# A change to a kernel

A Trainium2 kernel in raw Bass. Each change is traced through the code before it is run; then its result is given, and at the end why.

## The inputs

From the reference program:

~~~python
kernel_name = 'mk_decoder_preln_d1_seqx_r2_84d666'
~~~

The reference program's inputs, by name, type and shape:

~~~text
x: float32 [16, 100, 512]
ctx_1024: float32 [16, 722, 512]
L0_attn_WQ: float32 [512, 2048]
L0_attn_bQ: float32 [2048]
L0_attn_WK: float32 [512, 512]
L0_attn_bK: float32 [512]
L0_attn_WV: float32 [512, 2048]
L0_attn_bV: float32 [2048]
L0_attn_WO: float32 [512, 512]
L0_attn_bO: float32 [512]
L0_attn_sink_scalars: float32 [64]
L0_attn_v_nulls: float32 [64, 32]
L0_xattn_Wq: float32 [512, 512]
L0_xattn_bq: float32 [512]
L0_xattn_Wk: float32 [512, 512]
L0_xattn_bk: float32 [512]
L0_xattn_Wv: float32 [512, 512]
L0_xattn_bv: float32 [512]
L0_xattn_Wo: float32 [512, 512]
L0_xattn_bo: float32 [512]
L0_ffn_w_freq_real: float32 [512, 512]
L0_ffn_w_freq_imag: float32 [512, 512]
L0_ffn_bias: float32 [512]
~~~

## The kernel

This version passes the check below. Parts that the changes do not touch are left out, as marked.

~~~python
from contextlib import ExitStack
import numpy as np
import concourse.bass as bass
import concourse.mybir as mybir
F32 = mybir.dt.float32
F32R = mybir.dt.float32r
ALU = mybir.AluOpType
ACT = mybir.ActivationFunctionType
AX = mybir.AxisListType
B, T, D, KV = 16, 100, 512, 722
DH, NH, NBR = 32, 16, 4
CC = D // 128
BRANCHES = [(16, 0), (128, 16), (128, 0), (256, 144)]
LIVE = [br for br, (high, low) in enumerate(BRANCHES) if low < T]
NL = len(LIVE)
# ... lines 16 to 26 left out
    def count(self, per, k):
        n = self.const * per + k
        return n if self.reg is None else self.reg * (self.factor * per) + n
# ... lines 30 to 48 left out
def split3(pe, out, ah, al, bh, bl, start, stop):
    pe.matmul(out, ah, bh, start=start, stop=False)
    pe.matmul(out, ah, bl, start=False, stop=False)
    return pe.matmul(out, al, bh, start=False, stop=stop)
def row_stats(dve, order, x, stats, mv, done):
    order.after(order.mark(dve.bn_stats(stats, x)))
    order.after(order.mark(dve.bn_aggr(mv, stats)))
    dve.tensor_scalar(mv[:, 1:2], mv[:, 1:2], LN_EPS, None, ALU.add).then_inc(done, 1)
def spectral_program(nc, A, M):
    with ExitStack() as ctx:
        sb = lambda n, s, d=F32: ctx.enter_context(nc.sbuf_tensor(n, s, d))
        sem = lambda n: ctx.enter_context(nc.semaphore(n))
# ... lines 61 to 70 left out
        def _(sp):
            for n, t in mats.items():
                sp.dma_start(t[:, :, :], A[n].rearrange("(c p) o -> p c o", p=128)).then_inc(loaded, 16)
        @block.tensor
        def _(pe):
# ... lines 76 to 88 left out
            for jt in range(CC):
# ... lines 90 to 92 left out
                for i, (l, r, c) in enumerate(steps):
# ... lines 94 to 98 left out
        def _(act):
            outs = [(t[:, kt, :], 1.0) for t, _ in terms for kt in range(CC)]
            outs += [(M[:, jt, :], 1.0 / D) for jt in range(CC)]
            for n, (out, scale) in enumerate(outs):
                act.wait_ge(product, n + 1)
                act.activation(out, acc[:, n % 2, :], ACT.Copy, scale=scale).then_inc(kept, 1)
def self_program(nc, A, x1_dram):
    NQ = NL * D
    NQK = NQ + D
    QB = NQK // D
    HEADS = NQK // DH
# ... lines 110 to 124 stand in the diff
        bv3, vn3, es3, k3, r3, cb = (sb(n, [128, CC]) for n in ("bv3", "vn3", "es3", "k3", "r3", "cb"))
        bvl = sb("bvl", [128, NL, CC])
        xin, xn, xres, x1 = (sb(n, [T, D]) for n in ("xin", "xn", "xres", "x1"))
        stats, mv, rstd = sb("stats", [T, 6]), sb("mv", [T, 2]), sb("rstd", [T, 1])
        xT = sb("xT", [128, CC, T])
        xTh, xTl = sb("xTh", [128, CC, T], F32R), sb("xTl", [128, CC, T], F32R)
        xsum, out3 = sb("xsum", [128, CC]), sb("out3", [128, CC])
        qk, rq, ss = sb("qk", [T, NQK]), sb("rq", [T, NQK]), sb("ss", [T, HEADS])
# ... lines 133 to 139 stand in the diff
        pp, pq = ps("pp", [128, 2, 512]), ps("pq", [128, 4, 512])
        pt, pw = ps("pt", [128, 512]), ps("pw", [128, 512])
        x_in, xres_in, x1_out = sem("x_in"), sem("xres_in"), sem("x1_out")
        setup_in, null_in = sem("setup_in"), sem("null_in")
        dve_order, pool_order = sem("dve_order"), sem("pool_order")
        staged = [sem(f"staged{r}") for r in range(RING)]
        hi_made, lo_made = sem("hi_made"), sem("lo_made")
# ... lines 147 to 151 left out
        qk_mm, qk_ready, sq_ready, roped = sem("qk_mm"), sem("qk_ready"), sem("sq_ready"), sem("roped")
        v_mm, v_ready = sem("v_mm"), sem("v_ready")
        hT_mm, hT_hi, hT_lo = sem("hT_mm"), sem("hT_hi"), sem("hT_lo")
# ... lines 155 to 161 stand in the diff
            (ident[:, :], A["ident"]), (cos[:, :], A["cos"]), (sin[:, :], A["sin"]),
            (bias_qk[:, 0:NQ], A["bQ"][0:1, 0:NQ].broadcast_to((T, NQ))),
            (bias_qk[:, NQ:NQK], A["bK"][0:1, :].broadcast_to((T, D))),
            (bias_o[:, :], A["bO"][0:1, :].broadcast_to((T, D))),
            (bv3[:, :], A["bV_cols"][:, NL * CC:]),
            (vn3[:, :], A["v_nulls_cols"][:, NL * CC:]),
            (es3[:, :], A["sinks_cols"][:, NL * CC:]),
            (sinks0, A["sinks"][0:1, 0:NL * NH]),
            (rq[0:1, 0:NQ], A["v_nulls"][0:1, 0:NQ]),
# ... lines 171 to 177 stand in the diff
            body(At(-1), cur=False, prev=False, nxt=True)
            body(At(0), cur=True, prev=False, nxt=True)
            body(At(1), cur=True, prev=True, nxt=True)
# ... lines 181 to 183 left out
            body(At(B), cur=False, prev=True, nxt=False)
        def batch_of(dram, b, n):
            i = b.const + n if b.reg is None else b.reg + (b.const + n)
# ... lines 187 to 199 stand in the diff
                    sp.dma_start(xin[:, :], batch_of(A["x"], b, 1)).then_inc(x_in, 16)
                if prev:
                    need(sp, x1_ready, b.count(1, -1))
                    sp.dma_start(xres[:, :], batch_of(A["x"], b, -1)).then_inc(xres_in, 16)
                    sp.wait_ge(x1_ready, b.count(1, 0))
                    sp.dma_start(batch_of(x1_dram, b, -1), x1[:, :]).then_inc(x1_out, 16)
            each_batch(sp, body)
            sp.wait_ge(x1_out, 16 * B)
        @block.gpsimd
        def _(pool):
            for t, a in SETUP:
                pool.dma_start(t, a).then_inc(setup_in, 16)
            pool.wait_ge(null_weights, 1)
            pool.dma_start(E[T:T + 1, :, :, :].rearrange("p h n q -> p (h n q)"),
                           E[0:1, :, :, :].rearrange("p h n q -> p (h n q)")).then_inc(null_in, 16)
            pool.wait_ge(null_values, 1)
            pool.dma_start(V[T:T + 1, :, :, :].rearrange("p h n d -> p (h n d)"),
                           V[0:1, :, :, :].rearrange("p h n d -> p (h n d)")).then_inc(null_in, 16)
# ... lines 218 to 221 left out
            def body(b, cur, prev, nxt):
# ... lines 223 to 226 left out
                if prev:
                    pool.wait_ge(xres_in, b.count(16, 0))
                    pool.tensor_tensor(xres[:, :], xres[:, :], bias_o[:, :], ALU.add).then_inc(xres_ready, 1)
                for g in range(QB + 1):
                    if cur and g < NH // 4:
                        pool.wait_ge(e_ready, b.count(NH, 4 * g + 4))
                        order.mark(pool.tensor_tensor(step[:, :], minus_half[0:1, 0:1], minus_half[0:1, 0:1], ALU.mult))
                        for br in LIVE:
                            high, low = BRANCHES[br]
                            part = E[0:T, 4 * g:4 * g + 4, br, :]
                            windows = [(-low, 1)] + ([(high - 1, -1)] if high < T else [])
                            for base, sign in windows:
# ... lines 239 to 242 left out
                                if (g, br, sign) == (NH // 4 - 1, LIVE[-1], windows[-1][1]):
# ... lines 244 to 246 left out
                    if nxt and g:
                        part = ss[:, NH * (g - 1):NH * g]
                        pool.wait_ge(ss_ready, bn.count(QB, g))
                        pool.tensor_tensor(part, part, minus_half[:, 0:NH], ALU.pow).then_inc(norm_ready, 1)
                order.finish()
# ... lines 252 to 260 stand in the diff
            act.wait_ge(sink_steps, 2)
# ... lines 262 to 267 stand in the diff
            last.then_inc(null_weights, 1)
            def body(b, cur, prev, nxt):
                bn = b.next()
                if cur:
                    need(act, pv_mm, b.count(1, 0))
                    for br in range(NL):
                        act.wait_ge(v_mm, b.count(NL, br + 1))
                        act.activation(V[0:T, :, br, 0:DH], heads(pp[0:T, v_bank(br), :], NH),
                                       ACT.Copy).then_inc(v_ready, 1)
                    for g in range(QC // 4):
                        act.wait_ge(hT_mm, b.count(QC // 4, g + 1))
                        act.activation(qkTh[:, 4 * g:4 * g + 4, :], heads(pp[:, qk_bank(g), 0:4 * T], 4),
                                       ACT.Copy).then_inc(hT_hi, 1)
                if nxt:
                    act.wait_ge(xT_mm, bn.count(1, 1))
                    act.activation(xTh[:, :, :], heads(pt[:, 0:CC * T], CC), ACT.Copy).then_inc(xT_hi, 1)
                for g in range(QB + 1):
                    if cur and g < NH // 4:
                        for h in range(4 * g, 4 * g + 4):
                            act.wait_ge(s_mm, b.count(NH, h + 1))
                            act.activation(E[0:T, h, :, :], heads(pq[0:T, h % 4, 0:NL * T], NL), ACT.Exp).then_inc(e_ready, 1)
                    if nxt and g:
                        n = g - 1
                        if n == 0:
                            need(act, hT_mm, bn.count(QC // 4, 0))
                        act.wait_ge(qk_ready, bn.count(QB, g))
                        act.activation(rq[:, D * n:D * n + D], qk[:, D * n:D * n + D], ACT.Square).then_inc(sq_ready, 1)
# ... lines 295 to 304 stand in the diff
            then(dve.memset(V[:, :, :, :], 1.0))
            for br in range(NL):
                last = dve.tensor_tensor(V[0:1, :, br, 0:DH], heads(rq[0:1, D * br:D * br + D], NH),
                                         heads(tmp[0:1, D * br:D * br + D], NH), ALU.subtract)
                if br < NL - 1:
# ... lines 310 to 312 left out
            then(dve.tensor_tensor(cb[:, :], bvl[:, 0, :], bvl[:, 1, :], ALU.add))
            then(dve.tensor_tensor(cb[:, :], cb[:, :], bvl[:, 2, :], ALU.add))
            then(dve.tensor_scalar(cb[:, :], cb[:, :], 1.0 / NBR, None, ALU.mult))
            dve.wait_ge(sink_steps, 4)
            then(dve.tensor_tensor(k3[:, :], es3[:, :], vn3[:, :], ALU.mult))
# ... lines 318 to 324 stand in the diff
            even, odd = qk3[:, :, 0:DH:2], qk3[:, :, 1:DH:2]
            first, second = rq3[:, :, 0:half], rq3[:, :, half:DH]
            t3 = heads(tmp[:, 0:HEADS * half], HEADS)
            cos3, sin3 = (t[:, :].unsqueeze(1).broadcast_to((T, HEADS, DH // 2)) for t in (cos, sin))
            def body(b, cur, prev, nxt):
# ... lines 330 to 333 left out
                if prev:
                    dve.wait_ge(cT_mm, b.count(1, 0))
                    dve.wait_ge(out3_ready, b.count(1, 0))
                    dve.tensor_tensor(ctxT[:, :, :], heads(pt[:, 0:CC * T], CC),
                                      out3[:, :].unsqueeze(2).broadcast_to((128, CC, T)), ALU.add).then_inc(cT_ready, 1)
                if nxt:
                    need(dve, xT_mm, b.count(1, 1))
                    dve.wait_ge(rstd_ready, bn.count(1, 1))
                    dve.tensor_scalar(xn[:, :], xin[:, :], mv[:, 0:1], rstd[:, :],
                                      ALU.subtract, ALU.mult).then_inc(xn_ready, 1)
                if cur:
                    for g in range(QC // 4):
                        dve.wait_ge(hT_hi, b.count(QC // 4, g + 1))
                        dve.tensor_tensor(qkTl[:, 4 * g:4 * g + 4, :], heads(pp[:, qk_bank(g), 0:4 * T], 4),
                                          qkTh[:, 4 * g:4 * g + 4, :].bitcast(F32), ALU.subtract).then_inc(hT_lo, 1)
                if prev:
# ... lines 350 to 352 left out
                    dve.tensor_tensor(x1[:, :], pw[0:T, :], xres[:, :], ALU.add).then_inc(x1_ready, 1)
                if nxt:
                    dve.wait_ge(xT_hi, bn.count(1, 1))
                    dve.tensor_copy(xT[:, :, :], heads(pt[:, 0:CC * T], CC)).then_inc(xT_copy, 1)
                    dve.wait_ge(xT_copy, bn.count(1, 1))
                    dve.tensor_tensor(xTl[:, :, :], xT[:, :, :], xTh[:, :, :].bitcast(F32), ALU.subtract).then_inc(xT_lo, 1)
                    for n in range(QB + 1):
                        if n < QB:
                            dve.wait_ge(qk_mm, bn.count(QB, n + 1))
                            dve.tensor_tensor(qk[:, D * n:D * n + D], pp[0:T, qk_bank(n), :],
                                              bias_qk[:, D * n:D * n + D], ALU.add).then_inc(qk_ready, 1)
                        if n:
                            part = ss[:, NH * (n - 1):NH * n]
                            dve.wait_ge(sq_ready, bn.count(QB, n))
# ... lines 367 to 372 left out
                    dve.tensor_reduce(xsum[:, :], xT[:, :, :], AX.X, ALU.add).then_inc(sum_ready, 1)
                    dve.wait_ge(norm_ready, bn.count(QB, QB))
# ... lines 375 to 380 left out
                    dve.tensor_tensor(second, second, t3, ALU.add).then_inc(roped, 1)
                if cur:
                    dve.wait_ge(v3_mm, b.count(1, 1))
                    then(dve.tensor_tensor(out3[:, :], pw[:, 0:CC], k3[:, :], ALU.add))
                    then(dve.tensor_tensor(out3[:, :], out3[:, :], r3[:, :], ALU.mult))
                    dve.tensor_tensor(out3[:, :], out3[:, :], cb[:, :], ALU.add).then_inc(out3_ready, 1)
                    dve.wait_ge(roped, b.count(1, 1))
                    dve.wait_ge(pv_mm, b.count(1, 1))
                    pv = pq[0:T, :, 0:PV].rearrange("p k (n d) -> p k n d", d=DH + 1)
                    then(dve.tensor_scalar(rden[:, :].rearrange("p (k n) -> p k n", k=4), pv[:, :, :, DH],
                                           float(NBR), None, ALU.mult))
                    then(dve.reciprocal(rden[:, :], rden[:, :]))
                    t4 = tmp[:, :].rearrange("p (k n d) -> p k n d", k=4, d=DH)
                    n4 = HK * NL
                    for k in range(4):
                        ins = dve.tensor_tensor(t4[:, k], pv[:, k, :, 0:DH],
                                                rden[:, n4 * k:n4 * k + n4].unsqueeze(2).broadcast_to((T, n4, DH)), ALU.mult)
                        ins.then_inc(pv_used, 1)
                    dve.wait_ge(pv_used, b.count(4, 4))
                    t5 = tmp[:, :].rearrange("p (h n d) -> p n h d", h=NH, n=NL)
                    c3 = heads(ctxr[:, :], NH)
                    then(dve.tensor_tensor(c3, t5[:, 0], t5[:, 1], ALU.add))
                    dve.tensor_tensor(c3, c3, t5[:, 2], ALU.add).then_inc(ctx_ready, 1)
                order.finish()
# ... lines 405 to 411 stand in the diff
                    if cur:
                        if br < 2:
# ... lines 414 to 422 stand in the diff
                        for c in range(CC):
                            last = pe.transpose(pt[:, T * c:T * c + T], ctxr[:, 128 * c:128 * c + 128], ident[0:T, 0:T])
                        last.then_inc(cT_mm, 1)
                if cur:
                    pe.wait_ge(roped, b.count(1, 1))
                    for g in range(QC // 4):
                        if g < 2:
                            pe.wait_ge(v_ready, b.count(NL, 2 + g))
                        else:
                            pe.wait_ge(hT_lo, b.count(QC // 4, g - 1))
                        for i in range(4):
                            last = pe.transpose(pp[:, qk_bank(g), T * i:T * i + T],
                                                rq[:, 128 * (4 * g + i):128 * (4 * g + i) + 128], ident[0:T, 0:T])
                        last.then_inc(hT_mm, 1)
                if prev:
                    pe.wait_ge(cT_ready, b.count(1, 0))
                    for c in range(CC):
                        last = pe.matmul(pw[0:T, :], ctxT[:, c, :], WO[:, c, :], start=c == 0, stop=c == CC - 1)
# ... lines 441 to 449 left out
                for n in range(QB):
                    if cur:
                        for h in range(4 * n, 4 * n + 4):
                            if h < 4:
                                need(pe, pv_used, b.count(4, 0))
                            else:
                                pe.wait_ge(e_ready, b.count(NH, h - 3))
                            rows, g = slice(DH * (h % 4), DH * (h % 4) + DH), h // 4
                            q = lambda t: t[rows, g:NL * 4:4, :]
                            k = lambda t: t[rows, NL * 4 + g, :]
                            split3(pe, heads(pq[0:T, h % 4, 0:NL * T], NL), k(qkTh), k(qkTl), q(qkTh), q(qkTl),
                                   True, True).then_inc(s_mm, 1)
                    if nxt:
# ... lines 463 to 466 left out
                        else:
                            pe.wait_ge(qk_ready, bn.count(QB, n - 1))
                        cols = slice(D * n, D * n + D)
                        for c in range(CC):
                            last = split3(pe, pp[0:T, qk_bank(n), :], xTh[:, c, :], xTl[:, c, :],
                                          WqkH[:, c, cols], WqkL[:, c, cols], c == 0, c == CC - 1)
                        last.then_inc(qk_mm, 1)
                if cur:
                    pe.wait_ge(sum_ready, b.count(1, 1))
# ... lines 476 to 491 stand in the diff
class Tile:
    REST = 4 * T - 3 * 128
    def __init__(self, i):
# ... lines 495 to 497 left out
        self.rows = 4 * self.REST if self.rest else 128
        self.dims = 128 if self.rest else 2 * DH
    def blocks(self):
        if self.rest:
            return [(DH * g, slice(self.REST * g, self.REST * (g + 1)), 3 * DH, g, slice(T - self.REST, T))
                    for g in range(4)]
        out = []
        for n in range(2):
            h = self.t + n
            lo, hi = max(128 * self.t, T * h), min(128 * self.t + 128, T * h + T)
            out.append((DH * n, slice(lo - 128 * self.t, hi - 128 * self.t), DH * h, self.g, slice(lo - T * h, hi - T * h)))
        return out
def cross_program(nc, A, M, x1_dram, out_dram):
    NT = 13
    STEPS = [[Tile(i) for i in range(NT)][2 * s:2 * s + 2] for s in range(7)]
    TILES = [t for s in STEPS for t in s]
    KC = 6
    HALF = 3 * 128
    HALVES = [(0, HALF), (HALF, KV - HALF)]
    KEY0 = [128 * k for k in range(KC - 1)] + [KV - 128]
    SPLIT = 150
    RING = 4
# ... lines 520 to 526 stand in the diff
        ps = lambda n, s: ctx.enter_context(nc.psum_tensor("ca_" + n, s, F32))
        sem = lambda n: ctx.enter_context(nc.semaphore("ca_" + n))
        chunks = lambda t, n: t.rearrange("p (c d) -> p c d", c=n)
        WkH, WkL, WvH, WvL = (sb(n, [128, CC, D], F32R) for n in ("WkH", "WkL", "WvH", "WvL"))
# ... lines 531 to 533 left out
        bq, bk, bv = (sb(n, [128, CC]) for n in ("bq", "bk", "bv"))
# ... lines 535 to 541 left out
        V = [sb(f"V{p}", [128, KC, D]) for p in range(2)]
        QH, QL = sb("QH", [128, CC, 4 * T], F32R), sb("QL", [128, CC, 4 * T], F32R)
        REST = Tile.REST
        RH, RL = (sb(n, [128, 5 * 4 * REST], F32R) for n in ("RH", "RL"))
        S = [sb(f"S{r}", [128, KV]) for r in range(RING)]
        E = [sb(f"E{r}", [128, KV]) for r in range(RING)]
        W = [sb(f"W{r}", [128, KV]) for r in range(2)]
        top = [sb(f"top{r}", [128, TOPK]) for r in range(RING)]
# ... lines 550 to 556 left out
        xT = sb("xT", [128, CC, T])
        pS, pT = ps("pS", [128, 1024]), ps("pT", [128, 1024])
        pO, pF, pX = ps("pO", [128, 512]), ps("pF", [128, 2, 512]), ps("pX", [128, 512])
# ... lines 560 to 571 left out
        q_mm, q_ready, q_hi, q_lo = sem("q_mm"), sem("q_ready"), sem("q_hi"), sem("q_lo")
# ... lines 573 to 577 left out
        SETUP = [(WqT[:, :, :], A["WqT"].rearrange("(c p) o -> p c o", p=128)),
# ... lines 579 to 601 left out
        def tiles_at(s, b, par, tiles, prev, nxt):
# ... lines 603 to 609 left out
            if s < 6:
                coming = [(b, par, t) for t in STEPS[s + 1]] if tiles else []
            else:
                coming = [(nb, np_, t) for t in STEPS[0]] if nxt else []
# ... lines 614 to 618 left out
        def slices(s, part, b, par, tiles, nxt):
            if s == 0:
                return [(b, par, n) for n in PLAN[s][part]] if tiles else []
            return [(b.next(), 1 - par, n) for n in PLAN[s][part]] if nxt else []
        block = ctx.enter_context(nc.Block())
        @block.sync
        def _(sp):
            for t, a in SETUP:
                sp.dma_start(t, a).then_inc(setup_in, 16)
            for u, (w, _, _, c) in enumerate(WSPLIT):
                sp.dma_start(E[u % 4][:, 0:D] if u < 4 else S[u % 4][:, 0:D], w[128 * c:128 * c + 128, :]).then_inc(w_in, 16)
            def load_context(b, half):
                k0, kn = HALVES[half]
                i = b.const + 1 if b.reg is None else b.reg * b.factor + (b.const + 1)
                for piece in range(2):
                    need(sp, ctx_hi, b.next().count(4, 2 * half + piece))
                    need(sp, ctx_lo, b.next().count(4, 2 * half + piece))
                    src = A["ctxT"][bass.ds(i, 1), 256 * piece:256 * piece + 256, k0:k0 + kn]
                    sp.dma_start(raw[:, :, 0:kn], src.rearrange("o (c p) k -> p (o c) k", p=128)).then_inc(ctx_in, 16)
# ... lines 638 to 647 stand in the diff
            sp.sem_inc(x2_free, 16)
            each_batch(sp, body)
            sp.wait_ge(x2_free, 16 * B + 16)
        @block.gpsimd
        def _(pool):
            for t in (QH[:, :, :], QL[:, :, :], RH[:, :], RL[:, :]):
# ... lines 654 to 657 left out
            def key_low(bn, pn, n):
                half, _, g = SLICES[n]
# ... lines 660 to 662 left out
                pool.tensor_tensor(KL[pn][:, g, k0:k0 + kn], K32[:, 0:kn],
                                   KH[pn][:, g, k0:k0 + kn].bitcast(F32), ALU.subtract).then_inc(k_lo, 1)
            def context_low(bn, piece):
                kn, cs = HALVES[piece // 2][1], slice(2 * (piece % 2), 2 * (piece % 2) + 2)
                if piece % 2 == 0:
                    need(pool, kv_mm, bn.count(NSL, 7 * (piece // 2)))
                pool.wait_ge(ctx_hi, bn.count(4, piece + 1))
                pool.tensor_tensor(cL[:, cs, 0:kn], raw[:, :, 0:kn], cH[:, cs, 0:kn].bitcast(F32),
                                   ALU.subtract).then_inc(ctx_lo, 1)
            def body(b, par, tiles, prev, nxt):
                bn, pn = b.next(), 1 - par
                for s in range(7):
                    cur, last, coming = tiles_at(s, b, par, tiles, prev, nxt)
                    for tb, tp, t in last:
                        r = ring(t, tp)
                        pool.wait_ge(f_ready, tb.count(NT, t.i + 1))
                        pool.tensor_tensor(E[r][0:t.rows, :], E[r][0:t.rows, :], S[r][0:t.rows, :],
                                           ALU.subtract).then_inc(p_ready, 1)
# ... lines 681 to 683 left out
                    if s == 3 and prev:
                        pool.wait_ge(xn2_ready, b.count(1, 0))
                        pool.tensor_tensor(x2[:, :], x2[:, :], bias_f[:, :], ALU.add).then_inc(x2f_ready, 1)
                    if s == 4 and nxt:
# ... lines 688 to 690 left out
                        pool.tensor_tensor(xb[pn][:, :], xin[:, :], bias_o[:, :], ALU.add).then_inc(xb_ready, 1)
# ... lines 692 to 699 left out
        def _(pe):
            pe.wait_ge(setup_in, 16 * len(SETUP))
# ... lines 702 to 707 left out
            def project(bn, pn, n):
# ... lines 709 to 713 left out
                for c in range(CC):
                    if kind == "K":
                        cols = slice(128 * k, 128 * k + 128)
# ... lines 717 to 727 left out
            def score(tb, tp, t):
                if t.i == 0:
                    pe.wait_ge(q_lo, tb.count(5, 5))
                if t.t == 0 or t.rest:
                    pe.wait_ge(k_lo, tb.count(8, 5 + min(t.g, 3)))
                need(pe, s_ready, tb.count(NT, t.i))
                parts = [(slice(0, 512 - SPLIT), slice(SPLIT, 512)), (slice(512 - SPLIT, KV), slice(512, KV + SPLIT))]
                for keys, cols in parts:
                    out = pS[0:t.rows, cols]
                    if t.rest:
                        for g in range(4):
                            rows = slice(t.rows * g, t.rows * g + t.rows)
                            last = split3(pe, out, RH[:, rows], RL[:, rows], KH[tp][:, g, keys], KL[tp][:, g, keys],
                                          g == 0, g == 3)
                    else:
                        rows = slice(128 * t.t, 128 * t.t + 128)
                        last = split3(pe, out, QH[:, t.g, rows], QL[:, t.g, rows],
                                      KH[tp][:, t.g, keys], KL[tp][:, t.g, keys], True, True)
                last.then_inc(s_mm, 1)
# ... lines 747 to 770 left out
            def output_T(tb, tp, t):
                pe.wait_ge(o_ready, tb.count(NT, t.i + 1))
                settle(pe)
                pe.transpose(pO[0:t.dims, 256:256 + t.rows], On[0:t.rows, 0:t.dims],
                             ident[0:t.rows, 0:t.rows]).then_inc(ot_mm, 1)
            def body(b, par, tiles, prev, nxt):
                bn = b.next()
                for s in range(7):
                    cur, last, coming = tiles_at(s, b, par, tiles, prev, nxt)
                    if s == 1 and prev:
                        pe.wait_ge(ot_ready, b.count(NT, 0))
                        for c in range(CC):
                            ins = pe.matmul(pX[0:T, :], ctxT[:, c, :], WoT[:, c, :], start=c == 0, stop=c == CC - 1)
# ... lines 784 to 787 left out
                    if s == 4 and prev:
                        pe.wait_ge(x2T_ready, b.count(1, 0))
                        for c in range(CC):
                            ins = pe.matmul(pX[0:T, :], xT[:, c, :], M[:, c, :], start=c == 0, stop=c == CC - 1)
                        ins.then_inc(f_mm, 1)
                    if coming and s < 6:
                        score(*coming[0])
                    for x in late_tile(s, b, par, tiles, prev):
                        values(*x)
                    for x in slices(s, 0, b, par, tiles, nxt):
                        project(*x)
                    if last:
# ... lines 800 to 808 stand in the diff
                        pe.wait_ge(xn1_ready, bn.count(1, 1))
# ... lines 810 to 817 stand in the diff
                        pe.wait_ge(x1T_ready, bn.count(1, 1))
                        for o in range(CC):
                            for c in range(CC):
# ... lines 821 to 827 stand in the diff
        def _(act):
            for u, (_, wh, _, c) in enumerate(WSPLIT):
                src = E[u % 4] if u < 4 else S[u % 4]
                act.wait_ge(w_in, 16 * len(WSPLIT))
                act.activation(wh[:, c, :], src[:, 0:D], ACT.Copy).then_inc(w_hi, 1)
            act.wait_ge(setup_in, 16 * len(SETUP))
            act.wait_ge(w_lo, len(WSPLIT))
            act.wait_ge(zeroed, 5)
            def context_high(bn, piece):
                kn, cs = HALVES[piece // 2][1], slice(2 * (piece % 2), 2 * (piece % 2) + 2)
                if piece % 2 == 0:
                    need(act, kv_mm, bn.count(NSL, 7 * (piece // 2)))
                act.wait_ge(ctx_in, bn.count(64, 16 * (piece + 1)))
                act.activation(cH[:, cs, 0:kn], raw[:, :, 0:kn], ACT.Copy).then_inc(ctx_hi, 1)
            def keep(bn, pn, n):
                half, kind, k = SLICES[n]
                act.wait_ge(kv_mm, bn.count(NSL, n + 1))
                if kind == "V":
                    scale = tail_keys[:, 0:1] if k == KC - 1 else 1.0
                    act.activation(V[pn][:, k, :], pF[:, n % 2, :], ACT.Copy, scale=scale).then_inc(kv_out, 1)
# ... lines 848 to 851 left out
                act.activation(K32[:, 0:kn], pF[:, n % 2, 0:kn], ACT.Identity,
                               bias=bk[:, k:k + 1]).then_inc(kv_out, 1)
                act.wait_ge(kv_out, bn.count(NSL, n + 1))
                act.activation(KH[pn][:, k, k0:k0 + kn], K32[:, 0:kn], ACT.Copy).then_inc(k_hi, 1)
# ... lines 856 to 870 left out
            def keep_scores(tb, tp, t):
                ob, oi = before(tb, t, RING)
                need(act, p_ready, ob.count(NT, oi + 1))
                act.wait_ge(s_mm, tb.count(NT, t.i + 1))
                act.activation(S[ring(t, tp)][0:t.rows, :], scores[0:t.rows, :], ACT.Copy).then_inc(s_ready, 1)
            def keep_weights_T(tb, tp, t):
                need(act, o_mm, tb.count(NT, t.i))
                act.wait_ge(pt_mm, tb.count(NT, t.i + 1))
                act.activation(PT[:, :, 0:t.rows], chunks(pT[:, 0:KC * 128], KC)[:, :, 0:t.rows],
                               ACT.Copy).then_inc(pt_ready, 1)
            def normalise(tb, tp, t):
# ... lines 882 to 885 left out
                act.activation(On[0:t.rows, 0:t.dims], pO[0:t.rows, 0:t.dims], ACT.Copy,
                               scale=rZ[0:t.rows, r:r + 1]).then_inc(o_ready, 1)
            def place_output(tb, tp, t):
                if t.i == 0:
                    need(act, y_mm, tb.count(1, 0))
                act.wait_ge(ot_mm, tb.count(NT, t.i + 1))
                for p, cols, to, g, q in t.blocks():
                    ins = act.activation(ctxT[to:to + DH, g, q], pO[p:p + DH, 256 + cols.start:256 + cols.stop], ACT.Copy)
                ins.then_inc(ot_ready, 1)
            def body(b, par, tiles, prev, nxt):
                bn, pn = b.next(), 1 - par
                for s in range(7):
                    cur, last, coming = tiles_at(s, b, par, tiles, prev, nxt)
# ... lines 899 to 906 stand in the diff
                        act.activation(chunks(RH[3 * DH:128, :], 4)[:, :, 0:REST], xT[3 * DH:128, :, T - REST:T],
                                       ACT.Copy).then_inc(q_hi, 1)
                    for x in cur:
                        exps(*x)
                    if s == 3 and prev:
                        act.wait_ge(x2T_mm, b.count(1, 0))
                        act.activation(xT[:, :, :], chunks(pX[:, 0:CC * T], CC), ACT.Copy).then_inc(x2T_ready, 1)
                    if s in (1, 4) and nxt:
                        context_high(bn, 2 * (s // 3) + 1)
                    if coming and s < 6:
                        keep_scores(*coming[0])
                    for x in late_tile(s, b, par, tiles, prev):
                        normalise(*x)
                    for x in slices(s, 0, b, par, tiles, nxt):
                        keep(*x)
                    if last:
# ... lines 923 to 945 stand in the diff
            order = Order(dve, dve_order)
            dve.wait_ge(setup_in, 16 * len(SETUP))
            dve.tensor_copy(xT[:, :, :], bv[:, :].unsqueeze(2).broadcast_to((128, CC, T))).then_inc(zeroed, 1)
            for u, (_, wh, wl, c) in enumerate(WSPLIT):
                src = E[u % 4] if u < 4 else S[u % 4]
                dve.wait_ge(w_hi, u + 1)
                dve.tensor_tensor(wl[:, c, :], src[:, 0:D], wh[:, c, :].bitcast(F32), ALU.subtract).then_inc(w_lo, 1)
            dve.wait_ge(bias_mm, 1)
            dve.tensor_tensor(bias_o[:, :], pX[0:T, :], bias_o[:, :], ALU.add).then_inc(bias_ready, 1)
            def body(b, par, tiles, prev, nxt):
                bn, pb = b.next(), b.next(-1)
# ... lines 957 to 966 stand in the diff
                        need(dve, z_ready, ob.count(NT, oi + 1))
                        dve.wait_ge(s_ready, tb.count(NT, t.i + 1))
                        settle(dve)
                        order.after(max(order.n - 2, 0))
                        n_of[t.i] = order.mark(dve.max(top[r][rows, 0:8], S[r][rows, :]))
                    for tb, tp, t in cur:
                        r, rows = ring(t, tp), slice(0, t.rows)
# ... lines 974 to 976 left out
                    for k in range(TOPK // 8):
                        for tb, tp, t in cur:
                            r, rows, w = ring(t, tp), slice(0, t.rows), W[(t.i + tp) % 2]
# ... lines 980 to 983 left out
                        for tb, tp, t in cur:
                            r, rows, w = ring(t, tp), slice(0, t.rows), W[(t.i + tp) % 2]
# ... lines 986 to 996 left out
                        if k == 0:
                            for tb, tp, t in last:
                                r, rows = ring(t, tp), slice(0, t.rows)
# ... lines 1000 to 1004 left out
                                dve.wait_ge(x_in, bn.count(16, 16))
                                row_stats(dve, order, xin[:, :], stats[:, :], mv[:, :], var1_ready)
                        if k == 1 and s == 4 and prev:
# ... lines 1008 to 1019 stand in the diff
                                              ALU.subtract).then_inc(q_lo, 1)
                        if k == 2 and s == 1 and prev:
                            dve.wait_ge(y_mm, b.count(1, 0))
                            dve.wait_ge(xb_ready, b.count(1, 0))
                            dve.wait_ge(x2_free, b.count(16, 0))
                            dve.tensor_tensor(x2[:, :], pX[0:T, :], xb[1 - par][:, :], ALU.add).then_inc(x2_ready, 1)
                            dve.wait_ge(x2_ready, b.count(1, 0))
                            settle(dve)
                        if k == 2 and s == 2 and prev:
                            need(dve, x1T_mm, b.count(1, 1) if nxt or tiles else b.count(1, 0))
                            dve.wait_ge(rstd2_ready, b.count(1, 0))
                            dve.tensor_scalar(xn[:, :], x2[:, :], mv[:, 0:1], rstd[:, :],
                                              ALU.subtract, ALU.mult).then_inc(xn2_ready, 1)
                        if k == 2 and s == 4 and nxt:
                            need(dve, x2T_mm, b.count(1, 0))
                            dve.wait_ge(rstd1_ready, bn.count(1, 1))
                            dve.tensor_scalar(xn[:, :], xin[:, :], mv[:, 0:1], rstd[:, :],
                                              ALU.subtract, ALU.mult).then_inc(xn1_ready, 1)
                order.finish()
            each_batch(dve, body)
def program(nc, A, out):
# ... lines 1041 to 1045 left out
def kernel(**inputs):
# ... lines 1047 to 1050 left out
    cols = lambda v: np.ascontiguousarray(v.reshape(-1, 128).T)
# ... lines 1052 to 1075 left out
    A = {k: nc.dram_tensor("in_" + k, v.shape, F32, kind="ExternalInput").ap() for k, v in arrays.items()}
# ... lines 1077 to 1080 left out
~~~

## The check

Each version is built for the chip and then run in the instruction-level simulator with its race detector on. The run must end, and the outputs must be finite and agree with the reference within bounds. A version can fail by a data race, a semaphore race, a deadlock, NaN or inf, wrong values, a read of memory that it has not written, or a refusal by the build. The simulator fills memory that was never written with NaN and refuses most reads of bytes that still belong to an earlier tile. The race detector takes semaphore waits and drains, with what follows from them, as order. Queue order serves between TensorE's matmuls and transposes, except in the row-tile case below; on another engine it does not order a compute instruction's write after an earlier compute instruction's read, whatever the distance. It also counts as data races, when nothing orders them, two engines on one PSUM bank and 32-partition quadrant, reads included; two matmuls from different row tiles of one tiling mode into one bank and quadrant; and two Pool instructions in which different Q7 cores both read or both write the same 16 partitions, the cores being counted from each operand's start partition. A wait on an engine's compute instruction covers its earlier compute instructions. Most reads of SBUF or PSUM bytes last written under another tensor's name are refused, padding included.

## Change 1, to the kernel above

~~~diff
--- before.py
+++ after.py
@@ -110,15 +110,16 @@
     QC = NQK // 128
     HK = 4
     PV = HK * NL * (DH + 1)
-    RING = 4
+    RING = NH * NL * T // D
+    SV = 2
     with ExitStack() as ctx:
         sb = lambda n, s, d=F32: ctx.enter_context(nc.sbuf_tensor("sa_" + n, s, d))
         ps = lambda n, s: ctx.enter_context(nc.psum_tensor("sa_" + n, s, F32))
         sem = lambda n: ctx.enter_context(nc.semaphore("sa_" + n))
         heads = lambda t, n: t.rearrange("p (h d) -> p h d", h=n)
         WqkH, WqkL = sb("WqkH", [128, CC, NQK], F32R), sb("WqkL", [128, CC, NQK], F32R)
-        Wv, WO = sb("Wv", [128, CC, NBR * D]), sb("WO", [128, CC, D])
-        stage = sb("stage", [128, RING, D])
+        WvH, WvL = sb("WvH", [128, CC, SV * D], F32R), sb("WvL", [128, CC, SV * D], F32R)
+        Wv, WO = sb("Wv", [128, CC, (NBR - SV) * D]), sb("WO", [128, CC, D])
         ident = sb("ident", [128, 128])
         cos, sin = sb("cos", [T, DH // 2]), sb("sin", [T, DH // 2])
         bias_qk, bias_o = sb("bias_qk", [T, NQK]), sb("bias_o", [T, D])
@@ -133,7 +134,7 @@
         minus_half, step = sb("minus_half", [T, HEADS]), sb("step", [1, 1])
         tmp = sb("tmp", [T, NQ])
         qkTh, qkTl = sb("qkTh", [128, QC, T], F32R), sb("qkTl", [128, QC, T], F32R)
-        E = sb("E", [T + 1, NH, NL, T])
+        E = sb("E", [128, NH, NL, T])
         V = sb("V", [T + 1, NH, NL, DH + 1])
         rden = sb("rden", [T, NH * NL])
         ctxr, ctxT = sb("ctxr", [T, D]), sb("ctxT", [128, CC, T])
@@ -155,7 +156,11 @@
         s_mm, e_ready, masked = sem("s_mm"), sem("e_ready"), sem("masked")
         pv_mm, pv_used, ctx_ready = sem("pv_mm"), sem("pv_used"), sem("ctx_ready")
         cT_mm, cT_ready, y_mm, x1_ready = sem("cT_mm"), sem("cT_ready"), sem("y_mm"), sem("x1_ready")
-        UNITS = [(c, n) for c in range(CC) for n in range(QB)]
+        piece = lambda n: slice(D * n, D * n + D)
+        UNITS = [(A["WQ"] if n < NL else A["WK"], piece(n if n < NL else 0), WqkH, WqkL, c, piece(n))
+                 for c in range(CC) for n in range(QB)]
+        UNITS += [(A["WV"], piece(n), WvH, WvL, c, piece(n)) for c in range(CC) for n in range(SV)]
+        stage = [E[:, :, :, :].rearrange("p h n q -> p (h n q)")[:, piece(u)] for u in range(RING)]
         sinks0, tanh0, exp0 = (qk[0:1, 64 * n:64 * n + NH * NL] for n in range(3))
         SETUP = [
             (WO[:, :, :], A["WO"].rearrange("(c p) o -> p c o", p=128)),
@@ -171,7 +176,7 @@
             (tmp[0:1, 0:NQ], A["bV"][0:1, 0:NQ]),
         ]
         SETUP += [(bvl[:, n, :], A["bV_cols"][:, CC * n:CC * n + CC]) for n in range(NL)]
-        SETUP += [(Wv[:, c, :], A["WV"][128 * c:128 * c + 128, :]) for c in range(CC)]
+        SETUP += [(Wv[:, c, :], A["WV"][128 * c:128 * c + 128, SV * D:]) for c in range(CC)]
         v_bank, qk_bank = (lambda br: br % 2), (lambda n: (n + 1) % 2)
         block = ctx.enter_context(nc.Block())
         def each_batch(eng, body):
@@ -187,13 +192,11 @@
             return dram[bass.ds(i, 1)].rearrange("o t d -> (o t) d")
         @block.sync
         def _(sp):
-            for u, (c, n) in enumerate(UNITS):
+            for u, (w, cols, _, _, c, _) in enumerate(UNITS):
                 if u >= RING:
                     sp.wait_ge(hi_made, u - RING + 1)
                     sp.wait_ge(lo_made, u - RING + 1)
-                rows = slice(128 * c, 128 * c + 128)
-                src = A["WQ"][rows, D * n:D * n + D] if n < NL else A["WK"][rows, :]
-                sp.dma_start(stage[:, u % RING, :], src).then_inc(staged[u % RING], 16)
+                sp.dma_start(stage[u % RING], w[128 * c:128 * c + 128, cols]).then_inc(staged[u % RING], 16)
             def body(b, cur, prev, nxt):
                 if nxt:
                     need(sp, xn_ready, b.count(1, 1))
@@ -252,9 +255,9 @@
             each_batch(pool, body)
         @block.scalar
         def _(act):
-            for u, (c, n) in enumerate(UNITS):
+            for u, (_, _, high, _, c, to) in enumerate(UNITS):
                 act.wait_ge(staged[u % RING], 16 * (u // RING + 1))
-                act.activation(WqkH[:, c, D * n:D * n + D], stage[:, u % RING, :], ACT.Copy).then_inc(hi_made, 1)
+                act.activation(high[:, c, to], stage[u % RING], ACT.Copy).then_inc(hi_made, 1)
             act.wait_ge(setup_in, 16 * len(SETUP))
             act.activation(tanh0, sinks0, ACT.Tanh).then_inc(sink_steps, 1)
             act.activation(r3[:, :], es3[:, :], ACT.Tanh).then_inc(sink_steps, 1)
@@ -262,6 +265,7 @@
             act.activation(exp0, tanh0, ACT.Exp).then_inc(sink_steps, 1)
             act.activation(es3[:, :], r3[:, :], ACT.Exp).then_inc(sink_steps, 1)
             act.wait_ge(sink_steps, 4)
+            act.wait_ge(lo_made, len(UNITS))
             for br in range(NL):
                 w = exp0[:, NH * br:NH * br + NH].unsqueeze(2).broadcast_to((1, NH, T))
                 last = act.activation(E[0:1, :, br, :], w, ACT.Copy)
@@ -295,10 +299,10 @@
             each_batch(act, body)
         @block.vector
         def _(dve):
-            for u, (c, n) in enumerate(UNITS):
+            for u, (_, _, high, low, c, to) in enumerate(UNITS):
                 dve.wait_ge(hi_made, u + 1)
-                dve.tensor_tensor(WqkL[:, c, D * n:D * n + D], stage[:, u % RING, :],
-                                  WqkH[:, c, D * n:D * n + D].bitcast(F32), ALU.subtract).then_inc(lo_made, 1)
+                dve.tensor_tensor(low[:, c, to], stage[u % RING], high[:, c, to].bitcast(F32),
+                                  ALU.subtract).then_inc(lo_made, 1)
             order = Order(dve, dve_order)
             then = lambda ins: order.after(order.mark(ins))
             dve.wait_ge(setup_in, 16 * len(SETUP))
@@ -318,7 +322,6 @@
             then(dve.scalar_tensor_tensor(k3[:, :], bv3[:, :], float(T), k3[:, :], ALU.mult, ALU.add))
             then(dve.tensor_scalar(r3[:, :], es3[:, :], float(T), float(NBR), ALU.add, ALU.mult))
             then(dve.reciprocal(r3[:, :], r3[:, :]))
-            dve.wait_ge(null_in, 32)
             order.finish()
             half = DH // 2
             qk3, rq3 = heads(qk[:, :], HEADS), heads(rq[:, :], HEADS)
@@ -405,7 +408,7 @@
             each_batch(dve, body)
         @block.tensor
         def _(pe):
-            pe.wait_ge(lo_made, len(UNITS))
+            pe.wait_ge(lo_made, CC * QB)
             def body(b, cur, prev, nxt):
                 bn = b.next()
                 for br in range(NL):
@@ -414,9 +417,15 @@
                             pe.wait_ge(qk_ready, b.count(QB, QB - br))
                         else:
                             pe.wait_ge(v_ready, b.count(NL, br - 1))
+                        if not prev and br == 0:
+                            pe.wait_ge(lo_made, len(UNITS))
                         for c in range(CC):
-                            last = pe.matmul(pp[0:T, v_bank(br), :], xT[:, c, :], Wv[:, c, D * br:D * br + D],
-                                             start=c == 0, stop=c == CC - 1)
+                            if br < SV:
+                                last = split3(pe, pp[0:T, v_bank(br), :], xTh[:, c, :], xTl[:, c, :],
+                                              WvH[:, c, piece(br)], WvL[:, c, piece(br)], c == 0, c == CC - 1)
+                            else:
+                                last = pe.matmul(pp[0:T, v_bank(br), :], xT[:, c, :], Wv[:, c, piece(br - SV)],
+                                                 start=c == 0, stop=c == CC - 1)
                         last.then_inc(v_mm, 1)
                     if br == 1 and prev:
                         pe.wait_ge(ctx_ready, b.count(1, 0))
@@ -476,16 +485,18 @@
                     need(pe, x1_ready, b.count(1, 0))
                     for o in range(CC):
                         for c in range(CC):
-                            last = pe.matmul(pw[:, o:o + 1], Wv[:, c, NQ + 128 * o:NQ + 128 * o + 128],
+                            last = pe.matmul(pw[:, o:o + 1], Wv[:, c, NQ - SV * D + 128 * o:NQ - SV * D + 128 * o + 128],
                                              xsum[:, c:c + 1], start=c == 0, stop=c == CC - 1)
                     last.then_inc(v3_mm, 1)
                 if cur:
                     pe.wait_ge(v_ready, b.count(NL, NL))
                     pe.wait_ge(masked, b.count(1, 1))
+                    if not prev:
+                        pe.wait_ge(null_in, 32)
                     for h in range(NH):
                         for br in range(NL):
                             at = ((h % HK) * NL + br) * (DH + 1)
-                            last = pe.matmul(pq[0:T, h // HK, at:at + DH + 1], E[:, h, br, :], V[:, h, br, :],
+                            last = pe.matmul(pq[0:T, h // HK, at:at + DH + 1], E[0:T + 1, h, br, :], V[:, h, br, :],
                                              start=True, stop=True)
                     last.then_inc(pv_mm, 1)
             each_batch(pe, body)
@@ -520,7 +531,7 @@
     SLICES = [(half, kind, n) for half in range(2) for kind, n in
               [("K", g) for g in range(4)] + [("V", 3 * half + k) for k in range(3)]]
     NSL = len(SLICES)
-    PLAN = [([12, 13], []), ([], [0, 1]), ([2, 3], [4]), ([5, 6], []), ([], [7, 8]), ([9], [10]), ([11], [])]
+    PLAN = [([12, 13], []), ([], [0, 1]), ([2], [3]), ([4, 5], [6]), ([], [7, 8]), ([9], [10]), ([11], [])]
     assert [n for a, b in PLAN[1:] + PLAN[:1] for n in a + b] == list(range(NSL))
     with ExitStack() as ctx:
         sb = lambda n, s, d=F32: ctx.enter_context(nc.sbuf_tensor("ca_" + n, s, d))
@@ -638,10 +649,10 @@
             def body(b, par, tiles, prev, nxt):
                 if nxt:
                     load_context(b, 0)
-                    load_context(b, 1)
                     need(sp, xn1_ready, b.count(1, 1))
                     need(sp, xb_ready, b.count(1, 1))
                     sp.dma_start(xin[:, :], batch_of(x1_dram, b, 1)).then_inc(x_in, 16)
+                    load_context(b, 1)
                 if prev:
                     sp.wait_ge(out_ready, b.count(1, 0))
                     sp.dma_start(batch_of(out_dram, b, -1), x2[:, :]).then_inc(x2_free, 16)
@@ -800,9 +811,7 @@
                         weights_T(*last[0])
                     for x in late_tile(s, b, par, tiles, prev):
                         output_T(*x)
-                    if coming and s == 6:
-                        score(*coming[0])
-                    if len(coming) > 1:
+                    if s < 6 and len(coming) > 1:
                         score(*coming[1])
                     if s == 5 and nxt:
                         need(pe, out_ready, b.count(1, 0))
@@ -810,8 +819,14 @@
                         transposed(xn, x1T_mm)
                     if last:
                         values(*last[0])
+                    if s == 6 and coming:
+                        score(*coming[0])
                     if len(last) > 1:
                         weights_T(*last[1])
+                    if s == 6 and coming:
+                        score(*coming[1])
+                    if s == 5 and last:
+                        output_T(*last[0])
                     for x in slices(s, 1, b, par, tiles, nxt):
                         project(*x)
                     if s == 5 and nxt:
@@ -821,7 +836,7 @@
                                 ins = pe.matmul(pX[:, T * o:T * o + T], WqT[:, c, 128 * o:128 * o + 128], xT[:, c, :],
                                                 start=c == 0, stop=c == CC - 1)
                         ins.then_inc(q_mm, 1)
-                    if last:
+                    if s != 5 and last:
                         output_T(*last[0])
             each_batch(pe, body)
         @block.scalar
@@ -899,8 +914,12 @@
                     for x in last:
                         exps_left(*x)
                     if s == 6 and nxt:
+                        act.wait_ge(q_mm, bn.count(1, 1))
+                        for c in range(CC):
+                            act.activation(xT[:, c, :], pX[:, T * c:T * c + T], ACT.Identity,
+                                           bias=bq[:, c:c + 1]).then_inc(q_ready, 1)
                         need(act, s_mm, b.count(NT, NT))
-                        act.wait_ge(q_ready, bn.count(1, 1))
+                        act.wait_ge(q_ready, bn.count(CC, CC))
                         for h in range(4):
                             rows = slice(DH * h, DH * h + DH)
                             act.activation(QH[rows, :, T * h:T * h + T], xT[rows, :, :], ACT.Copy).then_inc(q_hi, 1)
@@ -923,23 +942,29 @@
                         keep_weights_T(*last[0])
                     for x in late_tile(s, b, par, tiles, prev):
                         place_output(*x)
-                    if s in (0, 3) and nxt:
-                        context_high(bn, 2 * (s // 3))
-                    if coming and s == 6:
-                        keep_scores(*coming[0])
-                    if len(coming) > 1:
+                    if s == 0 and nxt:
+                        context_high(bn, 0)
+                    if s < 6 and len(coming) > 1:
                         keep_scores(*coming[1])
                     if s == 5 and nxt:
                         act.wait_ge(x1T_mm, bn.count(1, 1))
                         act.activation(xT[:, :, :], chunks(pX[:, 0:CC * T], CC), ACT.Copy).then_inc(x1T_ready, 1)
                     if last:
                         normalise(*last[0])
+                    if s == 6 and coming:
+                        keep_scores(*coming[0])
                     if len(last) > 1:
                         keep_weights_T(*last[1])
+                    if s == 6 and coming:
+                        keep_scores(*coming[1])
+                    if s == 5 and last:
+                        place_output(*last[0])
                     for x in slices(s, 1, b, par, tiles, nxt):
                         keep(*x)
-                    if last:
+                    if s != 5 and last:
                         place_output(*last[0])
+                    if s == 3 and nxt:
+                        context_high(bn, 2)
             each_batch(act, body)
         @block.vector
         def _(dve):
@@ -957,10 +982,6 @@
                 for s in range(7):
                     cur, last, coming = tiles_at(s, b, par, tiles, prev, nxt)
                     n_of = {}
-                    if s == 6 and nxt:
-                        dve.wait_ge(q_mm, bn.count(1, 1))
-                        dve.tensor_tensor(xT[:, :, :], chunks(pX[:, 0:CC * T], CC),
-                                          bq[:, :].unsqueeze(2).broadcast_to((128, CC, T)), ALU.add).then_inc(q_ready, 1)
                     for tb, tp, t in cur:
                         r, rows = ring(t, tp), slice(0, t.rows)
                         ob, oi = before(tb, t, RING)
@@ -1008,12 +1029,12 @@
                             dve.wait_ge(f_mm, b.count(1, 0))
                             dve.wait_ge(x2f_ready, b.count(1, 0))
                             dve.tensor_tensor(x2[:, :], pX[0:T, :], x2[:, :], ALU.add).then_inc(out_ready, 1)
-                        if k == 0 and s == 6 and nxt:
-                            lows = [(QH, QL, slice(DH * h, DH * h + DH), h) for h in range(4)]
-                            for i, (qh, ql, rows, h) in enumerate(lows):
-                                dve.wait_ge(q_hi, bn.count(5, i + 1))
-                                dve.tensor_tensor(ql[rows, :, T * h:T * h + T], xT[rows, :, :],
-                                                  qh[rows, :, T * h:T * h + T].bitcast(F32), ALU.subtract).then_inc(q_lo, 1)
+                        if k == 1 and s == 6 and nxt:
+                            for h in range(4):
+                                rows, cols = slice(DH * h, DH * h + DH), slice(T * h, T * h + T)
+                                dve.wait_ge(q_hi, bn.count(5, h + 1))
+                                dve.tensor_tensor(QL[rows, :, cols], xT[rows, :, :], QH[rows, :, cols].bitcast(F32),
+                                                  ALU.subtract).then_inc(q_lo, 1)
                             dve.wait_ge(q_hi, bn.count(5, 5))
                             dve.tensor_tensor(chunks(RL[3 * DH:128, :], 4)[:, :, 0:REST], xT[3 * DH:128, :, T - REST:T],
                                               chunks(RH[3 * DH:128, :], 4)[:, :, 0:REST].bitcast(F32),
~~~

### Trace

Step 1. Hunks in order.
- Self sizes: RING 4 to 9, SV=2, new WvH/WvL (F32R), Wv narrowed, `stage` tensor gone.
- E grows to 128 partitions.
- UNITS gains 8 WV units; `stage` becomes nine slices of E; SETUP loads WV from column 1024.
- SP, ACT and DVE setup loops take tuples; ACT gains `act.wait_ge(lo_made, len(UNITS))`.
- DVE loses `dve.wait_ge(null_in, 32)`.
- PE waits for 16 units, then 24; branches 0 and 1 use split3; the v3 offset changes; PE gains the null_in wait; pv reads E[0:T + 1].
- Cross: PLAN moves slices 3, 4 and 6; SP loads xin before context half 1.
- PE and ACT reorder step 6 scores and step 5 output; q bias moves from DVE to ACT with four q_ready increments; context_high(2) moves to the end of step 3; q_lo moves to k == 1.

Step 2. Constants: live branches have low 0, 16, 0, so NL=3, NQ=1536, NQK=2048, QB=4, QC=16. RING = 4800//512 = 9; nine pieces end at 4608 of E's 4800 columns. UNITS = 16 + 8 = 24.

Step 3. Does self fit? In bytes per partition: Wqk 65536, WvH/L 32768, Wv 16384, WO 8192, ident 512, cos/sin 128, biases 10240, small columns 144, four [T,D] 8192, stats/mv/rstd 36, xT/xTh/xTl 4800, xsum/out3 32, qk/rq 16384, ss and minus_half 512, step 4, tmp 6144, qkT 12800, E 19200, V 6336, rden 192, ctxr/ctxT 3648. The total is 212184. The Trainium skill's SBUF page gives about 208 KiB usable, roughly 212,800, leaving about 600. Rounding small tensors to 32 bytes costs about 232. Whether M (8192 bytes) is live beside it is decided in the omitted `program` lines. The printed names alone fit; M stays a residual risk.

Step 4. Does the stage ring reuse a slot early? Unit 9 goes to slot 0 after hi_made >= 1 and lo_made >= 1, which are unit 0's increments. Unit 23 goes to slot 5 after 15 of each, covering unit 14. ACT waits for 16*(u//9+1) on the slot: 16, 32, then 48 for units 18 to 23. Each semaphore has one DMA in flight. The ring closes.

Step 5. Does ACT overwrite E[0:1] while staging is still read? `act.wait_ge(lo_made, len(UNITS))` covers DVE's reads, ACT's own reads (hi_made precedes each lo_made) and every staging DMA. Staging and E share one tensor name, and pv reads E[0:T + 1], rows written by exps and by the null DMA. Rows 101 to 127 are not read afterwards.

Step 6. Are the new weights right? Units 0 to 15 are Q/K, so `lo_made, CC * QB` guards qk. Branch 0 of the first batch waits for 24. Branch 2 reads Wv piece(0), original columns 1024 to 1535. v3 starts at 1536-1024 = 512 and ends at 1024, the tensor's width. xTh/xTl were already consumed by qk of the same batch, and the next overwrite waits for a later PE transpose. Nothing is wrong here.

Step 7. What did the removed `dve.wait_ge(null_in, 32)` protect? Two Pool-issued DMAs increment null_in. One reads E[0:1] and writes E[T:T + 1]; the other reads V[0:1] and writes V[T:T + 1]. The new PE wait comes directly before the pv matmuls, so reads of row 100 are safe in batch 0: `if not prev` holds there, and 32 needs both DMAs complete.

Row 0 is another matter: the DMAs read it. Who next writes row 0? In body At(0), ACT runs `act.activation(V[0:T, :, br, 0:DH], ...)` after `act.wait_ge(v_mm, b.count(NL, br + 1))`, and later `act.activation(E[0:T, h, :, :], ...)` after s_mm. `need(act, pv_mm, b.count(1, 0))` asks for a count of 0 in the first batch.

Step 8. Is there some path from DMA completion to those writes? Formerly DVE waited for null_in before its first body; DVE then made xn, on which qk_mm, v_mm and s_mm depended. That path is gone. Now v_mm for batch 0, branch 0 waits for qk_ready = 4 and lo_made = 24. Neither implies that a null DMA has finished. s_mm comes from roped, hT_hi and hT_lo, all DVE and ACT products. PE waits for null_in only after all 16 score heads, in the `masked` block. The ACT body has no null_in wait.

Pool issues the copies and goes on; by the DMA page, only the full semaphore increment shows that a DMA is done. Pool's later work therefore gives no order without a wait or an explicit drain. Lines 218 to 221 and 223 to 226 are left out; no printed Pool line waits for null_in or drains. On the printed lines, the DMA read of V[0:1] (waiting on null_values) and ACT's write of V[0:T], and likewise E[0:1] and the exps, have nothing between them. This is an unordered write after read, met in the first batch.

Step 9. Cross, PLAN: concatenating from entry 1 and then entry 0 gives 0 to 13, so the assert holds. context_high(2) needs kv_mm 7, that is slice 6, which now sits in part 1 of step 3; ACT keeps it just before. xin's load waits on xn1_ready and xb_ready of the previous round, already behind it, so the SP order causes no cycle.

Step 10. Step 6 scores: PE runs values, score 0, weights_T 1, score 1; ACT runs normalise, keep_scores 0, keep_weights_T 1, keep_scores 1. The orders match. Score 0 waits for q_lo 5, made by DVE at k == 1 after ACT's q_hi, which ACT issues before exps of tile 12; DVE needs nothing from those exps at that point. Step 5: normalise precedes output_T and place_output, and project(10) follows on both sides.

Step 11. q bias on ACT: `act.wait_ge(q_ready, bn.count(CC, CC))` matches four increments per batch, and DVE's xT read follows q_hi. bq[:, c:c + 1] is a legal per-partition bias. pX's next PE use follows ot_ready, later on ACT's queue.

Step 12. The deciding place is row 0 of V and E in batch 0. The missing order holds on every schedule as far as the printed lines show, and a detector working by order would report it however early the copies actually land. Space with M and an unseen Pool wait are the remaining doubts. The forecast is a data race between a null-row DMA's read and ACT's first writes.

Verdict before the run: it fails with a data race (chance of passing: 19 in 100).

### Result

The version failed with a data race.

~~~text
RaceCondition: Single-core race (core 0)
WRITE(sa_V) without proper synchronization with prior op READ(sa_V) that updates sa_null_in to 32, but this WRITE only waited on sa_null_in >= 0. The prior op is SDMA packets on SWDGE queue 0 (qPoolDynamic) engines 0,1,2,3,4,5,6,7,8,9,10,11,12,13,14,15 (#21 on engine 0).
Prior Instruction I-173 :  PL DMACopy wait:S[sa_null_values]>=1 out=[dt.float32@sa_V_set+158400:[[1584, 1], [99, 16], [1, 99]]] in=[dt.float32@sa_V_set:[[1584, 1], [99, 16], [1, 99]]] queue=qPoolDynamic mode=Copy oob_is_err=True cce_op=AluOpType.bypass single_packet=False ant_dge_precooked=False  update:S[sa_null_in]+=16
Current Instruction I-496 : ACT Activation wait:S[sa_v_mm]>=1 out=[dt.float32@sa_V_set:[[1584, 100], [99, 16], [1, 32]]] in=[dt.float32@sa_pp_set:[[1024, 100], [1, 512]], 0, 1, 0] func=ActivationFunctionType.Copy  update:S[sa_v_ready]++1
~~~

## Trying a fix

Steps 7 and 8 found this: I-173 is the Pool copy reading `V[0:1]`, I-496 is ACT's batch 0 write after `sa_v_mm` >= 1, and it knew only `sa_null_in` >= 0. A wait for 32 in ACT's first live batch covers V and E.

~~~diff
--- before.py
+++ after.py
@@ -275,4 +275,6 @@
                 if cur:
                     need(act, pv_mm, b.count(1, 0))
+                    if not prev:
+                        act.wait_ge(null_in, 32)
                     for br in range(NL):
                         act.wait_ge(v_mm, b.count(NL, br + 1))
~~~

ACT then holds 32 before its first V write and, later on its queue, before the first exps into E, so both row 0 reads are ordered; Pool's masks follow through e_ready. No cycle arises: null_weights is already issued by ACT, and null_values needs only DVE setup. Later batches inherit the order. The run started, so space fitted. The reordered cross program, with its left-out lines, is the remaining risk and may hide a second race. Chance of passing: 83 in 100.

The patched version passed the check.

The run confirms that ACT's wait removes the reported race and that no second fault shows in the check; the patched version was not run on a chip. The patch cures the fault. It gives up the overlap of the null-row copies with ACT's first V writes and with the ACT work queued behind them, while the work of `body(At(-1), ...)` may still overlap them. The wait for 32 in PE is now implied through `v_ready`. No run tested the E pair or the cross hunks alone.

## Why change 1 failed

The rule that decides the case is the Trainium skill's, on its page on DMA: only the full semaphore count shows that a DMA is done. Here nothing else shows that a copy has finished reading its source. Before the change, DVE's wait stood ahead of its first body, and xn, the transposes and `qk_ready` carried that order on to the v_mm matmuls and so to ACT.

On a chip (not run) a late copy could put batch-0 values in the null row; the long qk work before v_mm makes that unlikely in time, but nothing excludes it.

The trace in hindsight. Steps 7 and 8 decided it, and they hold. The message shows the V pair; the E pair named beside it is likely the same gap, not shown by the message. Recounted: RING 4800//512 = 9, 24 units, waits 16, 32, 48, v3 offset 512, and step 3's sum of 212184 with about 600 left. Step 8 rested partly on left-out Pool lines; the message settles that no unseen wait ordered this write. The space doubt about M is settled too, since the program was built and simulated. The cross reorderings of steps 9 to 11 stay in the patched version, which passed.

To carry over. When a wait on a DMA's semaphore is moved to the consumer of the destination, check also who next overwrites the DMA's source, and whether any order from completion to that write remains.
